# A change to a kernel

A Trainium2 kernel in raw Bass. Each change is traced through the code before it is run; then its result is given, and at the end why.

## The inputs

From the reference program:

~~~python
kernel_name = 'mk_xattn_ffn_d1_seqx_r4_61f9c6'
~~~

The reference program's inputs, by name, type and shape:

~~~text
x: float32 [4, 1024, 256]
ctx_1024: float32 [4, 77, 256]
L0_xattn_Wq: float32 [256, 256]
L0_xattn_bq: float32 [256]
L0_xattn_Wk: float32 [256, 256]
L0_xattn_bk: float32 [256]
L0_xattn_Wv: float32 [256, 256]
L0_xattn_bv: float32 [256]
L0_xattn_Wo: float32 [256, 256]
L0_xattn_bo: float32 [256]
L0_ffn_w_fc: float32 [1024, 256]
L0_ffn_b_fc: float32 [1024]
L0_ffn_w_proj: float32 [256, 1024]
L0_ffn_b_proj: float32 [256]
~~~

## The kernel

This version passes the check below. Parts that the changes do not touch are left out, as marked.

~~~python
from contextlib import ExitStack
import concourse.bass as bass
from concourse import mybir
ALU = mybir.AluOpType
ACT = mybir.ActivationFunctionType
AX = mybir.AxisListType
F32 = mybir.dt.float32
BF16 = mybir.dt.bfloat16
I32 = mybir.dt.int32
P = 128
T = 512
S = T // P
EPS = 1e-5
TINY = 2.0 ** -126
EXP_MASK = 0x7F800000
MAGIC = 1.5 * 2.0 ** (23 - 3)
MAGIC_BF = 1.5 * 2.0 ** (7 - 3)
class Tile:
    def __init__(self, i, off):
        self.i, self.off = i, off
        self.n = 2 * i + off
        self.u = off % 2
        self.pair = i + off // 2
    @property
    def next(self):
        return Tile(self.i, self.off + 1)
    @property
    def prev(self):
        return Tile(self.i, self.off - 1)
    def at(self, d):
        return Tile(self.i, self.off + d)
class Near:
    def __init__(self, t, last):
        n = t.off if isinstance(t.i, int) else 2
        self.b2, self.b1, self.a1, self.a2 = n >= 2, n >= 1, n < last, n < last - 1
tile = Tile
def wait(eng, sem, value):
    if isinstance(value, int) and value <= 0:
        return
    eng.wait_ge(sem, value)
def wait_apart(eng, sem, value, passed):
    wait(eng, sem, value)
    if not isinstance(value, int):
        eng.sem_inc(passed, 1)
def by_block(v, mag):
    vb = v.rearrange("p (b k) -> p b k", k=32)
    return vb, mag.unsqueeze(2).to_broadcast([P, vb.shape[1], 32])
def add_magic(v, mag):
    vb, mb = by_block(v, mag)
    return vb, vb, mb, ALU.add
def sub_magic(v, mag, dst):
    vb, mb = by_block(v, mag)
    return dst.rearrange("p (b k) -> p b k", k=32), vb, mb, ALU.subtract
def xattn_ffn(nc, x, ctx_in, Wq, bq, Wk, bk, Wv, bv, Wo, bo, w_fc, b_fc, w_proj, b_proj, out):
    B, SEQ, D = x.shape
    KEYS = ctx_in.shape[1]
    H, DH = 16, 16
    HID = w_fc.shape[0]
    KC = D // P
    G = 2
    PAIRS = H // 2
    MAIN = 64
    SLOT = 16
    KP = MAIN + SLOT
    REST = KEYS - MAIN
    MC = HID // P
    NT = B * SEQ // T
    NB = D // 32
    assert (D, H * DH, T * 2, KC, MC) == (256, D, SEQ, 2, 8) and 0 < REST <= SLOT
    x_t = x.rearrange("b s d -> (b s) d").rearrange("(t p s) d -> t p s d", p=P, s=S)
    out_t = out.rearrange("b s d -> (b s) d").rearrange("(t p s) d -> t p s d", p=P, s=S)
    ctx_rows = ctx_in.rearrange("b k d -> (b k) d")
    CR = B * KEYS
    CONSTS = 10
    es = ExitStack()
    with es:
        def sb(name, shape, dt=F32):
            return es.enter_context(nc.sbuf_tensor(name, shape, dt))
        def sem(name):
            return es.enter_context(nc.semaphore(name))
# ... lines 81 to 135 left out
        def early(cols):
            at[0] += cols
            return x1[:, at[0] - cols:at[0]]
# ... lines 139 to 151 left out
        xq = sb("xq", [P, S * D], BF16)
# ... lines 153 to 158 left out
        ps = es.enter_context(nc.psum_tensor("ps", [P, 8, 512], F32))
# ... lines 160 to 206 left out
        s_mx = sem("max_ready")
# ... lines 208 to 220 left out
        s_qt2 = sem("xq_step")
        s_xq = sem("xq_ready")
        s_xqT = sem("xq_transposed")
        s_xqTc = sem("xqT_copied")
        s_f1 = sem("ffn1_done")
# ... lines 226 to 238 left out
        V_BANK = (PVV, MI, MI + 1, MI)
        BY_POOL, BY_DVE = ((0, 1), (1, 2), (2, 3), (3, 4), (6, 7), (7, 8)), ((4, 5), (5, 6))
        LAST_F2 = 2
        LAST_BY_POOL, LAST_BY_DVE = ((0, 2), (6, 7)), ((2, 4), (4, 6), (7, 8))
        first = Tile(0, 0)
        def load_x(act, t):
            wait_apart(act, s_xn1, t.n - 1, s_past_act)
            wait_apart(act, s_xb, t.n - 1, s_past_act)
            act.dma_start(x_in[:, t.u, :, :], x_t[t.n, :, :, :]).then_inc(s_x[t.u], 16)
        def load_v(sp, b, g):
            for n, v in enumerate((v_main, v_rest)):
                sp.dma_start(v_st[:, g, n * P:(n + 1) * P], v[:, b, g * P:(g + 1) * P]).then_inc(s_vst[g], 16)
        def stack_q(sp, t):
            wait_apart(sp, s_sa, 10 * (t.n - 1), s_past_sp)
            for r, (q, ready) in enumerate(((q_hi, s_qhi), (q_lo, s_qlo), (q_hi, s_qhi))):
                if r < 2:
                    wait_apart(sp, ready, 2 * t.n + 2, s_past_sp)
                for jj in range(4):
                    sp.dma_start(stack[32 * r:32 * r + 32, t.u, jj:PAIRS:4, :],
                                 q[32 * jj:32 * jj + 32, :, :]).then_inc(s_qst[t.u], 16)
        def stack_max(sp, t):
            wait_apart(sp, s_mTc, t.n + 1, s_past_sp)
            sp.dma_start(stack[96:98, t.u, :, :], maxT[:, :]).then_inc(s_mst[t.u], 16)
        QDMA, MDMA = 12 * 16, 16
        def sp_step(sp, t):
            near = Near(t, NT - 1)
            if near.a1:
                stack_q(sp, t.at(1))
            if near.a1 and t.u == 1:
                wait_apart(sp, s_pv, 10 * t.n + 5, s_past_sp)
                load_v(sp, t.pair + 1, 0)
            if near.a1:
                stack_max(sp, t.at(1))
            if near.a1 and t.u == 1:
                wait_apart(sp, s_pv, 10 * t.n + 10, s_past_sp)
                load_v(sp, t.pair + 1, 1)
        def pe_ffn1(pe, t, lo, hi):
            for m in range(lo, hi):
                wait(pe, s_gelu, 8 * t.n + m - 3)
                for k in range(KC):
                    i = nc.tensor.matmul(ps[:, m % 4, :], wfT[:, k, m, :], xqT[:, k, bass.ds(t.n * T, T)],
                                         start=(k == 0), stop=(k == KC - 1))
                i.then_inc(s_f1, 1)
        def pe_amaxT(pe, t):
            wait(pe, s_am, t.n + 1)
            wait(pe, s_pt, 3 * t.n - 2)
            for s in range(S):
                i = nc.tensor.transpose(ps[:, 4, s * P:(s + 1) * P], amax[:, s * P:(s + 1) * P], ident[:, :])
            i.then_inc(s_at, 1)
        def pe_magic(pe, t):
            wait(pe, s_pa, t.n + 1)
            wait(pe, s_mb, t.n)
            for s in range(S):
                i = nc.tensor.matmul(ps[:, 5, s * P:(s + 1) * P],
                                     pow_all[:, s, :], magic_eye[:, :],
                                     start=True, stop=True)
            i.then_inc(s_mr, 1)
        def pe_ffn2(pe, t, s):
            is_last = isinstance(t.n, int) and t.n == NT - 1
            if s == 0:
                wait(pe, s_addp, len(BY_POOL) * t.n + len(LAST_BY_POOL if is_last else BY_POOL))
                wait(pe, s_addd, len(BY_DVE) * t.n + len(LAST_BY_DVE if is_last else BY_DVE))
                if is_last:
                    wait(pe, s_gelu, MC * NT)
                else:
                    wait(pe, s_y, t.n)
            tok = slice(s * P, (s + 1) * P)
            dst = ps[:, (LAST_F2 if is_last else 6) + s // 2, (s % 2) * D:(s % 2) * D + D]
            for m in range(MC):
                nc.tensor.matmul(dst, hq[:, t.u, m, tok], wpT[:, m, :], start=(m == 0), stop=False)
            i = nc.tensor.matmul(dst, mag_hid[:, t.u, tok], neg_wsum[:, :], start=False, stop=True)
            if s == S - 1 or (is_last and s == 1):
                i.then_inc(s_f2, 1)
        def pe_step2(pe, t):
            near = Near(t, NT - 1)
            for s in range(S):
                if near.a2:
                    pe_ffn1(pe, t.at(2), 2 * s, 2 * s + 2)
                if near.b1:
                    pe_ffn2(pe, t.at(-1), s)
                if near.b1 and not near.b2 and s == 1:
                    wait(pe, s_mb, 2)
                    pe_xqT(pe, Tile(0, NT - 1), 16 * NT)
                if near.a1 and s == S - 2:
                    pe_amaxT(pe, t.at(1))
            if near.b1 and not near.b2:
                wait(pe, s_xqTc, NT)
            if near.a1:
                pe_magic(pe, t.at(1))
        def phase2_tensor(pe):
            t, last = Tile(0, 0), Tile(0, NT - 1)
            pe.wait_ge(s_exp, 10 * NT)
            pe.wait_ge(s_wc, 2)
            pe_ffn1(pe, t, 0, 2)
            pe.wait_ge(s_att, 2 * NT)
            pe_ffn1(pe, t, 2, 4)
            pe.wait_ge(s_x1, NT - 1)
            for s in range(S):
                pe_wo(pe, last, s)
            pe_ffn1(pe, t, 4, MC)
            pe.wait_ge(s_xqTc, NT - 2)
            pe_xqT(pe, last.prev, 16 * NT)
            pe_ffn1(pe, t.next, 0, 4)
            pe_amaxT(pe, t)
            pe_ffn1(pe, t.next, 4, MC)
            pe.wait_ge(s_xqTc, NT - 1)
            pe_magic(pe, t)
            pe.wait_ge(s_x1, NT)
            pe.wait_ge(s_ws, 1)
            steps(pe, pe_step2)
            for s in range(S):
                pe_ffn2(pe, last, s)
        def act_gelu(act, t, lo, hi):
            for m in range(lo, hi):
                wait(act, s_f1, 8 * t.n + m + 1)
                for parts, done in ((BY_POOL, s_addp), (BY_DVE, s_addd)):
                    for n, (lo, hi) in enumerate(parts):
                        if lo == m:
                            wait(act, done, len(parts) * (t.n - 2) + n + 1)
                nc.scalar.activation(hid[:, t.u, m, :], ps[:, m % 4, :], ACT.Gelu, bias=b_hid[:, m:m + 1]).then_inc(s_gelu, 1)
        def act_pow(act, t):
            wait(act, s_pt, 3 * t.n + 3)
            wait(act, s_mr, t.n)
            nc.scalar.activation(pow_all[:, :, :].rearrange("p s (b q) -> p s b q", q=4),
                                 pow_tok[:, :].rearrange("p (s b) -> p s b", s=S).unsqueeze(3).to_broadcast([P, S, 32, 4]), ACT.Copy).then_inc(s_pa, 1)
        def act_mag(act, t):
            wait(act, s_mr, t.n + 1)
            wait(act, s_f2, t.n - 1)
            nc.scalar.activation(mag_hid[:, t.u, :], ps[:, 5, :], ACT.Copy).then_inc(s_mb, 1)
        def act_step2(act, t):
            near = Near(t, NT - 1)
            if near.a2:
                act_gelu(act, t.at(2), 0, 6)
            if near.b1 and not near.b2:
                act_xqT(act, Tile(0, NT - 1))
            if near.a1:
                act_pow(act, t.at(1))
            if near.a2:
                act_gelu(act, t.at(2), 6, 8)
            if near.a1:
                act_mag(act, t.at(1))
        def phase2_scalar(act):
            t, last = Tile(0, 0), Tile(0, NT - 1)
            for s in range(S):
                act_xn2(act, last.prev, s)
            act.wait_ge(s_pv, 10 * NT)
            act_gelu(act, t, 0, MC)
            act_xqT(act, last.prev)
            act_gelu(act, t.next, 0, MC)
            act_pow(act, t)
            act_mag(act, t)
            for s in range(S):
                act_xn2(act, last, s)
            steps(act, act_step2)
        def dve_amax(dve, t):
            wait(dve, s_gelu, 8 * t.n + MC)
            wait(dve, s_at, t.n)
            nc.vector.tensor_reduce(amax, hid[:, t.u, :, :].rearrange("p m n -> p n m"), AX.X, ALU.max,
                                    apply_absolute_value=True).then_inc(s_am, 1)
        def dve_pow(dve, t):
            wait(dve, s_at, t.n + 1)
            wait(dve, s_pa, t.n)
            nc.vector.tensor_reduce(pow_tok[:, :], ps[:, 4, :].rearrange("p (b q) -> p b q", q=4),
                                    AX.X, ALU.max).then_inc(s_pt, 1)
            wait(dve, s_pt, 3 * t.n + 1)
            nc.vector.tensor_scalar(pow_tok[:, :], pow_tok[:, :], TINY, None, ALU.max).then_inc(s_pt, 1)
            wait(dve, s_pt, 3 * t.n + 2)
            nc.vector.tensor_scalar(pow_tok[:, :].bitcast(I32), pow_tok[:, :].bitcast(I32), EXP_MASK, None,
                                    ALU.bitwise_and).then_inc(s_pt, 1)
        def quantise_hid(eng, engine, t, lo, hi, done):
            wait(eng, s_mb, t.n + 1)
            wait(eng, s_f2, t.n - 1)
            engine.tensor_tensor(hq[:, t.u, lo:hi, :], hid[:, t.u, lo:hi, :],
                                 mag_hid[:, t.u, :].unsqueeze(1).to_broadcast([P, hi - lo, T]), ALU.add).then_inc(done, 1)
        def dve_y(dve, t):
            wait(dve, s_f2, t.n + 1)
            wait(dve, s_x1b, t.n + 1)
            wait(dve, s_out[t.u], 16 * (t.pair + 1))
            nc.vector.tensor_tensor(y[:, t.u, :, :].rearrange("p s d -> p (s d)"),
                                    ps[:, 6:8, :].rearrange("p b n -> p (b n)"),
                                    x1[:, bass.ds(t.n * (S * D), S * D)], ALU.add).then_inc(s_y, 1)
        def dve_step2(dve, t):
            near = Near(t, NT - 1)
            if near.b2:
                dve_y(dve, t.at(-2))
            if near.a1:
                dve_amax(dve, t.at(1))
            else:
                x1_bp(nc.vector, t.at(-1))
            for lo, hi in BY_DVE if near.a1 else LAST_BY_DVE:
                quantise_hid(dve, nc.vector, t, lo, hi, s_addd)
            if near.a1:
                dve_pow(dve, t.at(1))
            if not near.b1:
                dve_amax2(dve, Tile(0, NT - 1))
        def phase2_vector(dve):
            last = Tile(0, NT - 1)
            dve.wait_ge(s_wc, 4)
            with nc.allow_low_precision(reason="the sums have at most 8 bits"):
                nc.vector.tensor_reduce(neg_wsum[:, :], wpT[:, :, :].rearrange("p m d -> p d m"), AX.X, ALU.add,
                                        negate=True).then_inc(s_ws, 1)
            dve_amax2(dve, last.prev)
            dve_x1(dve, last)
            dve_ln2_stats(dve, last)
            dve_amax(dve, Tile(0, 0))
            dve_pow(dve, Tile(0, 0))
            steps(dve, dve_step2)
            dve_y(dve, last.prev)
            x1_bp(nc.vector, last)
            for h in range(2):
                dve.wait_ge(s_f2, NT + h)
                dve.wait_ge(s_x1b, NT)
                dve.wait_ge(s_out[1], 16 * (NT // 2))
                nc.vector.tensor_tensor(y[:, 1, 2 * h:2 * h + 2, :].rearrange("p s d -> p (s d)"), ps[:, LAST_F2 + h, :],
                                        x1[:, ((NT - 1) * S + 2 * h) * D:((NT - 1) * S + 2 * h + 2) * D],
                                        ALU.add).then_inc(s_y, 1)
        def x1_bp(engine, t):
            engine.tensor_tensor(x1[:, bass.ds(t.n * (S * D), S * D)].rearrange("p (s d) -> p s d", d=D),
                                 x1[:, bass.ds(t.n * (S * D), S * D)].rearrange("p (s d) -> p s d", d=D),
                                 bp_all[:, :].unsqueeze(1).to_broadcast([P, S, D]), ALU.add).then_inc(s_x1b, 1)
        def pool_step2(pool, t):
            for lo, hi in BY_POOL if Near(t, NT - 1).a1 else LAST_BY_POOL:
                quantise_hid(pool, nc.gpsimd, t, lo, hi, s_addp)
            near = Near(t, NT - 1)
            if not near.b1:
                pool_xq(pool, Tile(0, NT - 1))
        def phase2_sync(sp):
            with sp.Fori(0, NT // 2 - 1) as i:
                for off in range(2):
                    t = tile(i, off)
                    wait_apart(sp, s_y, t.n + 1, s_past_sp)
                    sp.dma_start(out_t[t.n, :, :, :], y[:, t.u, :, :]).then_inc(s_out[t.u], 16)
            sp.wait_ge(s_y, NT - 1)
            sp.dma_start(out_t[NT - 2, :, :, :], y[:, 0, :, :]).then_inc(s_out[0], 16)
            for h in range(2):
                sp.wait_ge(s_y, NT + h)
                sp.dma_start(out_t[NT - 1, :, 2 * h:2 * h + 2, :], y[:, 1, 2 * h:2 * h + 2, :]).then_inc(s_out[1], 16)
            sp.wait_ge(s_out[0], 16 * (NT // 2 + 1))
            sp.wait_ge(s_out[1], 16 * (NT // 2 + 2))
        def steps(eng, step):
            step(eng, Tile(0, 0))
            step(eng, Tile(0, 1))
            with eng.Fori(0, NT // 2 - 2) as i:
                step(eng, Tile(i, 2))
                step(eng, Tile(i, 3))
            step(eng, Tile(0, NT - 2))
            step(eng, Tile(0, NT - 1))
        block = es.enter_context(nc.Block())
        @block.sync
        def _(sp):
            def load_w(n, w):
                sp.dma_start(w_nat[:, n, :, :], w.rearrange("(o p) d -> p o d", p=P)).then_inc(s_w[n], 16)
            sp.dma_start(ctx_nat[:, 0:2, :], ctx_rows[0:2 * P, :].rearrange("(c p) d -> p c d", p=P)).then_inc(s_ctx, 16)
            sp.dma_start(ctx_nat[0:CR - 2 * P, 2, :], ctx_rows[2 * P:CR, :]).then_inc(s_ctx, 16)
            sp.dma_start(x_in[:, 0, :, :], x_t[0, :, :, :]).then_inc(s_x[0], 16)
            load_w(0, Wk)
            load_w(2, Wq)
            for n, b in enumerate((bq, bk)):
                for g in range(G):
                    sp.dma_start(b_qk[:, n, g:g + 1], b[g * P:(g + 1) * P].rearrange("(p o) -> p o", o=1)).then_inc(s_bqk, 16)
            load_w(1, Wv)
            for k in range(KC):
                sp.dma_start(bv_nat[:, k:k + 1], bv[k * P:(k + 1) * P].rearrange("(p o) -> p o", o=1)).then_inc(s_bv, 16)
            sp.dma_start(x_in[:, 1, :, :], x_t[1, :, :, :]).then_inc(s_x[1], 16)
            load_w(3, Wo)
            sp.dma_start(bo_all[:, :], bo.partition_broadcast(P)).then_inc(s_bias, 16)
            sp.dma_start(wf_nat[:, :], w_fc.rearrange("(p m) d -> p (m d)", m=MC)).then_inc(s_wf, 16)
            sp.dma_start(wp_nat[:, :].rearrange("p (o n) -> p o n", o=2),
                         w_proj.rearrange("(o p) n -> p o n", p=P)).then_inc(s_wp, 16)
            sp.dma_start(bp_all[:, :], b_proj.partition_broadcast(P)).then_inc(s_bias, 16)
            sp.dma_start(b_hid[:, :], b_fc.rearrange("(p m) -> p m", m=MC)).then_inc(s_bias, 16)
            for u in range(2):
                sp.sem_inc(s_out[u], 16)
            stack_q(sp, first)
            stack_max(sp, first)
            steps(sp, sp_step)
            phase2_sync(sp)
        def rstd(pool, t, mv, dst, bias, step, done):
            wait(pool, step, 3 * t.n + 3)
            wait(pool, s_xn1 if mv is mv1 else s_xn2, t.n)
            nc.gpsimd.tensor_tensor(dst[:, :], mv[:, :, 1], neg_half[:, :], ALU.pow).then_inc(done, 1)
            wait(pool, done, 2 * t.n + 1)
            nc.gpsimd.tensor_tensor(bias[:, :], mv[:, :, 0], dst[:, :], ALU.mult).then_inc(done, 1)
        def add_bo(pool, t):
            wait(pool, s_x[t.u], 16 * (t.pair + 1))
            wait(pool, s_x1, t.n - 1)
            nc.gpsimd.tensor_tensor(x_bo[:, t.u, :, :], x_in[:, t.u, :, :],
                                    bo_all[:, :].unsqueeze(1).to_broadcast([P, S, D]), ALU.add).then_inc(s_xb, 1)
        def pool_xq(pool, t):
            wait(pool, s_qt2, 5 * t.n + 4)
            nc.gpsimd.tensor_tensor(*add_magic(xn2[:, :], mag2[:, :])).then_inc(s_qt2, 1)
            wait(pool, s_qt2, 5 * t.n + 5)
            nc.gpsimd.tensor_tensor(*sub_magic(xn2[:, :], mag2[:, :], xq[:, :])).then_inc(s_xq, 1)
        def quantise_weights(pool, n):
            w, dst = ((wf_nat, wf_q), (wp_nat, wp_q))[n]
            pool.wait_ge(s_tw, 4)
            pool.wait_ge(s_wqs, 5 * n + 4)
            nc.gpsimd.tensor_tensor(*add_magic(w, wf_mag[:, :])).then_inc(s_wqs, 1)
            pool.wait_ge(s_wqs, 5 * n + 5)
            nc.gpsimd.tensor_tensor(*sub_magic(w, wf_mag[:, :], dst)).then_inc(s_wq, 1)
        def pool_step(pool, t):
            near = Near(t, NT - 1)
            if near.a2:
                rstd(pool, t.at(2), mv1, rstd1, bias1, s_ln1, s_rs1)
            if near.b2:
                pool_xq(pool, t.at(-2))
                if near.a1:
                    x1_bp(nc.gpsimd, t.at(-2))
            if near.a1:
                add_bo(pool, t.at(1))
            if not near.b2:
                quantise_weights(pool, t.off)
            if near.b1:
                rstd(pool, t.at(-1), mv2, rstd2, bias2, s_ln2, s_rs2)
            if not near.a1:
                x1_bp(nc.gpsimd, t.at(-2))
        @block.gpsimd
        def _(pool):
            g = nc.gpsimd
            g.memset(ident[:, :], 0.0).then_inc(s_eye, 1)
            g.memset(ident_bf[:, :], 0.0).then_inc(s_eye, 1)
            g.memset(magic_eye[:, :], 0.0).then_inc(s_eye, 1)
            g.memset(neg_half[:, :], -0.5).then_inc(s_const, 1)
            for n, (m, v) in enumerate(((ident, 1.0), (ident_bf, 1.0), (magic_eye, MAGIC_BF))):
                pool.wait_ge(s_eye, 3 + n)
                g.affine_select(out=m[:, :], in_=m[:, :], compare_op=ALU.not_equal, fill=v, base=0,
                                pattern=[[-1, P]], channel_multiplier=1).then_inc(s_eye, 1)
            g.memset(head_mask[:, :], 1.0).then_inc(s_const, 1)
            g.memset(one_rest[:, :], 1.0).then_inc(s_const, 1)
            pool.wait_ge(s_const, 3)
            g.affine_select(out=head_mask[:, :], in_=head_mask[:, :], compare_op=ALU.is_ge, fill=0.0, base=0,
                            pattern=[[-DH, 8]], channel_multiplier=1).then_inc(s_const, 1)
            rest = one_rest[:, :].rearrange("p (j c) -> p j c", c=2 * DH)
            g.affine_select(out=rest, in_=rest, compare_op=ALU.is_ge, fill=0.0, base=0,
                            pattern=[[-2 * SLOT, 4], [0, 2 * DH]], channel_multiplier=1).then_inc(s_const, 1)
            pool.wait_ge(s_const, 5)
            g.affine_select(out=head_mask[:, :], in_=head_mask[:, :], compare_op=ALU.is_ge, fill=0.0, base=DH - 1,
                            pattern=[[DH, 8]], channel_multiplier=-1).then_inc(s_const, 1)
            g.affine_select(out=rest, in_=rest, compare_op=ALU.is_ge, fill=0.0, base=2 * REST - 1,
                            pattern=[[2 * SLOT, 4], [0, 2 * DH]], channel_multiplier=-1).then_inc(s_const, 1)
            g.memset(move[:, :, :], 0.0).then_inc(s_const, 1)
            g.memset(ctx_rest[:, :, :, :], 0.0).then_inc(s_const, 1)
            pool.wait_ge(s_const, 9)
            g.memset(k_all[:, :, :, 2 * KEYS:].rearrange("p b j k -> p (b j) k"), 0.0).then_inc(s_const, 1)
            pool.wait_ge(s_const, CONSTS)
            rstd(pool, first, mv1, rstd1, bias1, s_ln1, s_rs1)
            rstd(pool, first.next, mv1, rstd1, bias1, s_ln1, s_rs1)
            pool.wait_ge(s_bo, 1)
            add_bo(pool, first)
            steps(pool, pool_step)
            last = Tile(0, NT - 1)
            pool_xq(pool, last.prev)
            rstd(pool, last, mv2, rstd2, bias2, s_ln2, s_rs2)
            steps(pool, pool_step2)
        def pe_xT(pe, t):
            wait(pe, s_xn1, t.n + 1)
            wait(pe, s_qlo, 2 * t.n)
            wait(pe, s_x1, t.n - 2)
            for k in range(KC):
                for s in range(S):
                    i = nc.tensor.transpose(ps[:, MI + k, s * P:(s + 1) * P], xn1[:, s, k * P:(k + 1) * P], ident[:, :])
                i.then_inc(s_xT, 1)
        def pe_q(pe, t, g, k):
            wait(pe, s_xTc, 2 * t.n + 2)
            i = nc.tensor.matmul(ps[:, MI + g, :], wT[:, 2, k, g * P:(g + 1) * P], xnT[:, k, :],
                                 start=(k == 0), stop=(k == KC - 1))
            if k == KC - 1:
                i.then_inc(s_q, 1)
        def pe_q_but_last(pe, t):
            for g, k in ((0, 0), (0, 1), (1, 0)):
                pe_q(pe, t, g, k)
        def pe_max_scores(pe, t, n):
            s, g, f = n // 4, n // 2 % 2, n % 2
            if n == 0:
                wait(pe, s_qhi, 2 * t.n + 2)
                wait(pe, s_kblk, G * (t.n // 2 + 1) if isinstance(t.n, int) and t.n < 3 else G * B)
                wait(pe, s_mTc, t.n)
            wait(pe, s_mx, 16 * t.n + n - 1)
            if n == 1:
                wait(pe, s_xqTc, t.n - 3)
            nc.tensor.matmul(ps[:, SB0 + f, 0:4 * KEYS], q_hi[:, g, s * P:(s + 1) * P],
                             kblk[:, t.pair, g, 2 * f:2 * f + 2, 0:2 * KEYS], start=True, stop=True).then_inc(s_sb, 1)
        def pe_maxT(pe, t):
            wait(pe, s_mx, 16 * t.n + 16)
            for s in range(S):
                i = nc.tensor.transpose(ps_bf[0:H, SB0, s * P:(s + 1) * P], neg_max[:, s, :], ident_bf[:, :])
            i.then_inc(s_mT, 1)
        def pe_scores(pe, t, n):
            g, j = n // 5, n % 5
            if n == 0:
                wait(pe, s_kr, t.pair + 1)
                wait(pe, s_qst[t.u], QDMA * (t.pair + 1))
                wait(pe, s_mst[t.u], MDMA * (t.pair + 1))
            wait(pe, s_exp, 10 * t.n + n - 1)
            if j == 0:
                for jj in range(4):
                    i = nc.tensor.matmul(ps[32 * jj:32 * jj + 32, SA0 + n % 2, :], k_rest[:, 4 * g + jj, :],
                                         stack[0:98, t.u, 4 * g + jj, :], start=True, stop=True)
            else:
                i = nc.tensor.matmul(ps[:, SA0 + n % 2, :], k_all[0:98, t.pair, 4 * g + j - 1, 0:2 * MAIN],
                                     stack[0:98, t.u, 4 * g + j - 1, :], start=True, stop=True)
            i.then_inc(s_sa, 1)
        def pe_pv(pe, t, n, ones):
            g, j = n // 5, n % 5
            if j == 0:
                if not ones:
                    wait(pe, s_vst[g], 32 * t.pair)
                    wait(pe, s_att, 2 * t.n + g)
                    wait(pe, s_exp, 10 * t.n + n + 1)
                i = nc.tensor.matmul(ps[:, PVV + ones, :], one_rest[:, :] if ones else v_st[:, g, P:2 * P],
                                     prob[:, 0, :], start=True, stop=False)
            else:
                if not ones:
                    wait(pe, s_exp, 10 * t.n + n + 1)
                q = slice(32 * (j - 1), 32 * j)
                i = nc.tensor.matmul(ps[q, PVV + ones, :], one_main[:, :] if ones else v_st[:, g, q],
                                     prob[:, j, :], start=False, stop=True)
            if ones:
                i.then_inc(s_pv, 1)
        def pe_wo(pe, t, s, q_read=0):
            if s == 0:
                wait(pe, s_att, 2 * t.n + 2)
                wait(pe, s_qlo, q_read)
            for g in range(G):
                i = nc.tensor.matmul(ps[:, MI + s // 2, (s % 2) * D:(s % 2) * D + D],
                                     attnT[t.u][:, g, s * P:(s + 1) * P], wT[:, 3, g, :],
                                     start=(g == 0), stop=(g == G - 1))
            if s == S - 1:
                i.then_inc(s_wo, 1)
        def pe_xqT(pe, t, mx_read):
            wait(pe, s_xq, t.n + 1)
            wait(pe, s_mx, mx_read)
            for k in range(KC):
                for s in range(S):
                    i = nc.tensor.transpose(ps_bf[:, SB0 + 1, k * T + s * P:k * T + (s + 1) * P],
                                            xq[:, s * D + k * P:s * D + (k + 1) * P], ident_bf[:, :])
            i.then_inc(s_xqT, 1)
        def pe_ffn_weights(pe, n):
            pe.wait_ge(s_wq, n + 1)
            pe.wait_ge(s_mTc, NT)
            pe.wait_ge(s_xqTc, NT - 3)
            for f in range(2):
                if n:
                    pe.wait_ge(s_wc, 2)
                for m in range(8):
                    if n == 0:
                        src = wf_q.rearrange("p (m d) -> p m d", m=MC)[:, m, f * P:(f + 1) * P]
                    else:
                        src = wp_q.rearrange("p (o r m) -> p o m r", o=2, m=MC)[:, m % 2, 4 * f + m // 2, :]
                    i = nc.tensor.transpose(ps_bf[:, SB0 + f, m * P:(m + 1) * P], src, ident_bf[:, :])
                i.then_inc(s_wt, 1)
        def pe_step(pe, t):
            near = Near(t, NT - 1)
            def scores(*n):
                for m in n:
                    pe_scores(pe, t, m)
            def max_units(*units):
                if near.a1:
                    for unit in units:
                        pe_max_scores(pe, t.at(1), unit)
            def products(n, between=()):
                pe_pv(pe, t, n, 0)
                max_units(*between)
                pe_pv(pe, t, n, 1)
            scores(0, 1)
            if not near.b2:
                pe.wait_ge(s_sel, 1 + t.off)
            if near.a1:
# ... lines 707 to 755 left out
            if not near.a1:
                pe.wait_ge(s_wc, 4)
            if near.b2:
                pe_xqT(pe, t.at(-2), 16 * (t.n + 2) if near.a1 else 16 * NT)
            if near.a2:
                pe_q_but_last(pe, t.at(2))
        def pe_wT(pe, n, bank, read):
            pe.wait_ge(s_w[n], 16)
            wait(pe, s_cw, read)
            for k in range(KC):
                for o in range(2):
                    i = nc.tensor.transpose(ps[:, bank, (2 * k + o) * P:(2 * k + o + 1) * P],
                                            w_nat[:, n, o, k * P:(k + 1) * P], ident[:, :])
            i.then_inc(s_tw, 1)
        def pe_move_k(pe, j):
            g, jj = j // 4, j % 4
            wait(pe, s_kall, 2 * (j - 1))
            nc.tensor.matmul(ps[0:96, j % 2, 0:CR], move[:, jj, 0:96], kT_hi[:, g, :], start=True, stop=False)
            nc.tensor.matmul(ps[0:96, j % 2, 0:CR], move[:, jj, 64:160], kT_lo[:, g, :], start=False, stop=True).then_inc(s_k3, 1)
        def pe_v(pe, b, parts=(0, 1)):
            wait(pe, s_cv, 4 * (b + 1))
            wait(pe, s_vn, 2 * (b - 1))
            for n in parts:
                c = (ctx_main, ctx_rest)[n]
                dst = ps[:, V_BANK[b], n * D:(n + 1) * D]
                for k in range(KC):
                    i = nc.tensor.matmul(dst, c[:, k, b, :], wT[:, 1, k, :], start=(k == 0), stop=(k == KC - 1))
            if n == 1:
                i.then_inc(s_v, 1)
        @block.tensor
        def _(pe):
            pe.wait_ge(s_eye, 6)
            pe.wait_ge(s_ctx, 32)
            for k in range(KC):
                for c in range(3):
                    r = min(P, CR - c * P)
                    i = nc.tensor.transpose(ps[:, 4 + k, c * P:c * P + r], ctx_nat[0:r, c, k * P:(k + 1) * P], ident[0:r, 0:r])
                i.then_inc(s_tc, 1)
            pe_wT(pe, 0, 0, 0)
            pe_wT(pe, 2, 1, 0)
            pe.wait_ge(s_cc, 2)
            pe.wait_ge(s_cw, 1)
            for g in range(G):
                for k in range(KC):
                    i = nc.tensor.matmul(ps[:, 2 + g, 0:CR], wT[:, 0, k, g * P:(g + 1) * P], ctxT[:, k, :],
                                         start=(k == 0), stop=(k == KC - 1))
                i.then_inc(s_k, 1)
                if g == 0:
                    pe_xT(pe, first)
            pe.wait_ge(s_cw, 2)
            pe_wT(pe, 1, 0, 1)
            pe_wT(pe, 3, 1, 2)
            pe_q_but_last(pe, first)
            pe.wait_ge(s_mv, 2)
            pe.wait_ge(s_cw, 4)
            pe.wait_ge(s_klo, G)
            pe_move_k(pe, 0)
            pe_q(pe, first, 1, 1)
            pe_move_k(pe, 1)
            pe.wait_ge(s_bva, 1)
            for k in range(KC):
                i = nc.tensor.matmul(ps[:, PVV + 1, 0:D], bv_all[:, k, :], wT[:, 3, k, :], start=(k == 0), stop=(k == KC - 1))
            i.then_inc(s_bvo, 1)
            for n in range(16):
                pe_max_scores(pe, first, n)
                if n < 6:
                    pe_move_k(pe, n + 2)
                if n in (6, 9):
                    pe_v(pe, 0, (n // 9,))
                if n == 11:
                    pe_xT(pe, first.next)
            pe_maxT(pe, first)
            pe_q_but_last(pe, first.next)
            pe.wait_ge(s_vn, 2)
            pe.wait_ge(s_kall, 2 * PAIRS)
            pe.wait_ge(s_sel, 1)
            steps(pe, pe_step)
            phase2_tensor(pe)
        def act_xT(act, t, k):
            wait(act, s_q, 2 * t.n)
            wait(act, s_xT, 2 * t.n + k + 1)
            nc.scalar.activation(xnT[:, k, :], ps[:, MI + k, :], ACT.Copy).then_inc(s_xTc, 1)
        def act_qhi(act, t, g):
            wait(act, s_q, 2 * t.n + g + 1)
            if g == 0:
                wait(act, s_sb, 16 * t.n)
                prev_stacked(act, t)
            nc.scalar.activation(q_hi[:, g, :], ps[:, MI + g, :], ACT.Identity,
                                 bias=b_qk[:, 0, g:g + 1]).then_inc(s_qhi, 1)
        def prev_stacked(eng, t):
            if isinstance(t.n, int) and t.n == 0:
                return
            u = 1 - t.u
            wait(eng, s_qst[u], QDMA * (t.pair + t.u))
        def act_maxT(act, t):
            wait(act, s_mT, t.n + 1)
            if not (isinstance(t.n, int) and t.n == 0):
                wait(act, s_mst[1 - t.u], MDMA * (t.pair + t.u))
            nc.scalar.activation(maxT[:, :], ps_bf[0:H, SB0, 0:T], ACT.Copy).then_inc(s_mTc, 1)
        def act_exp(act, t, n):
            wait(act, s_sa, 10 * t.n + n + 1)
            wait(act, s_pv, 10 * t.n + n - 4)
            nc.scalar.activation(prob[:, n % 5, :], ps[:, SA0 + n % 2, :], ACT.Exp, scale=DH ** -0.5).then_inc(s_exp, 1)
        def act_rsum(act, t, g):
            wait(act, s_pv, 10 * t.n + 5 * (g + 1))
            wait(act, s_rsum, 2 * t.n + g)
            nc.scalar.activation(ln_sum[:, :], ps[:, PVV + 1, :], ACT.Ln).then_inc(s_ln, 1)
            wait(act, s_ln, 2 * t.n + g + 1)
            wait(act, s_att, 2 * t.n + g - 1)
            nc.scalar.activation(rsum[:, g, :], ln_sum[:, :], ACT.Exp, scale=-1.0).then_inc(s_rsum, 1)
        def act_xqT(act, t):
            wait(act, s_xqT, t.n + 1)
            nc.scalar.activation(xqT[:, :, bass.ds(t.n * T, T)], ps_bf[:, SB0 + 1, :].rearrange("p (k n) -> p k n", k=KC),
                                 ACT.Copy).then_inc(s_xqTc, 1)
        def act_xn1(act, t, s):
            if s == 0:
                wait(act, s_rs1, 2 * t.n + 2)
                wait(act, s_xT, 2 * t.n)
            i = nc.scalar.activation(xn1[:, s, :], x_in[:, t.u, s, :], ACT.Identity, bias=bias1[:, s:s + 1],
                                     scale=rstd1[:, s:s + 1])
            if s == S - 1:
                i.then_inc(s_xn1, 1)
        def act_xn2(act, t, s):
            if s == 0:
                wait_apart(act, s_rs2, 2 * t.n + 2, s_past_act)
                wait_apart(act, s_xq, t.n, s_past_act)
            i = nc.scalar.activation(xn2[:, s * D:(s + 1) * D], x1[:, bass.ds(t.n * (S * D) + s * D, D)], ACT.Identity,
                                     bias=bias2[:, s:s + 1], scale=rstd2[:, s:s + 1])
            if s == S - 1:
                i.then_inc(s_xn2, 1)
        def act_k_rest(act, b):
            nc.scalar.activation(k_rest[:, :, :], k_all[:, b, :, 2 * MAIN:], ACT.Copy).then_inc(s_kr, 1)
        def act_max_rows(b):
            nc.scalar.activation(k_all[96:98, b:b + 2, :, 0:2 * KEYS].rearrange("p b j (k i) -> p (b j) k i", i=2),
                                 ident[96:98, 96:98].unsqueeze(1).unsqueeze(1).to_broadcast([2, 2 * PAIRS, KEYS, 2]),
                                 ACT.Copy).then_inc(s_sel, 1)
        def act_ctx(b):
            for k in range(KC):
                rows = ctxT[:, k, b * KEYS:(b + 1) * KEYS]
                nc.scalar.activation(ctx_main[:, k, b, :].rearrange("p (n i) -> p n i", i=2),
                                     rows[:, 0:MAIN].unsqueeze(2).to_broadcast([P, MAIN, 2]), ACT.Copy).then_inc(s_cv, 1)
                dst = ctx_rest[:, k, b, :].rearrange("p (j n i) -> p j n i", j=4, i=2)
                nc.scalar.activation(dst[:, :, 0:REST, :],
                                     rows[:, MAIN:].unsqueeze(1).unsqueeze(3).to_broadcast([P, 4, REST, 2]),
                                     ACT.Copy).then_inc(s_cv, 1)
        def act_ffn_weights(act, n):
            for f in range(2):
                act.wait_ge(s_wt, 2 * n + f + 1)
                dst = wpT[:, 4 * f:4 * (f + 1), :] if n else wfT[:, f, :, :]
                nc.scalar.activation(dst.rearrange("p a b -> p (a b)"), ps_bf[:, SB0 + f, :], ACT.Copy).then_inc(s_wc, 1)
        def act_step(act, t):
            near = Near(t, NT - 1)
            act_exp(act, t, 0)
            act_exp(act, t, 1)
            if near.a2:
                load_x(act, t.at(2))
            if near.a1:
                act_qhi(act, t.at(1), 0)
                act_qhi(act, t.at(1), 1)
            if near.b2:
                act_xn2(act, t.at(-2), 0)
            if not near.a1:
                act_ffn_weights(act, 0)
            for n in range(2, 10):
                act_exp(act, t, n)
                if not near.b1 and 2 <= n < 5:
                    act_ctx(n - 1)
                if not near.b1 and n == 7:
                    act_max_rows(2)
                if not near.a1 and n == 7:
                    act_ffn_weights(act, 1)
                if near.b2 and 2 <= n < 5:
                    act_xn2(act, t.at(-2), n - 1)
                if n == 5:
                    act_rsum(act, t, 0)
                    if near.a1 and t.u == 1:
                        act_k_rest(act, t.pair + 1)
                    if near.a2:
                        for s in range(S):
                            act_xn1(act, t.at(2), s)
                if near.a2 and n == 8:
                    for k in range(KC):
                        act_xT(act, t.at(2), k)
            if near.a1:
                act_maxT(act, t.at(1))
            act_rsum(act, t, 1)
            if near.b2:
                act_xqT(act, t.at(-2))
        @block.scalar
        def _(act):
            act.preload_act_table_set("natural_log_exp_and_others")
            act.wait_ge(s_eye, 4)
            act_max_rows(0)
            for k in range(KC):
                act.wait_ge(s_tc, k + 1)
                nc.scalar.activation(ctxT[:, k, :], ps[:, 4 + k, 0:CR], ACT.Copy).then_inc(s_cc, 1)
            def act_wT(n, made):
                act.wait_ge(s_tw, made)
                nc.scalar.activation(wT[:, n, :, :].rearrange("p k d -> p (k d)"), ps[:, (made - 1) % 2, :],
                                     ACT.Copy).then_inc(s_cw, 1)
            act_wT(0, 1)
            act_wT(2, 2)
            for s in range(S):
                act_xn1(act, first, s)
            act.wait_ge(s_bqk, 16 * 2 * G)
            def act_khi(g):
                act.wait_ge(s_k, g + 1)
                nc.scalar.activation(kT_hi[:, g, :], ps[:, 2 + g, 0:CR], ACT.Identity, bias=b_qk[:, 1, g:g + 1]).then_inc(s_khi, 1)
            act_khi(0)
            for k in range(KC):
                act_xT(act, first, k)
            act_khi(1)
            act_wT(1, 3)
            act_wT(3, 4)
            act.wait_ge(s_const, CONSTS)
            act.wait_ge(s_cc, 2)
            act_ctx(0)
            act_qhi(act, first, 0)
            act.wait_ge(s_one, 2)
            for j in range(PAIRS):
                if j == 1:
                    act_qhi(act, first, 1)
                if j == 6:
                    for s in range(S):
                        act_xn1(act, first.next, s)
                act.wait_ge(s_k3, j + 1)
                for i in range(2):
                    nc.scalar.activation(k_all[0:96, :, j, i:2 * KEYS:2],
                                         ps[0:96, j % 2, 0:CR].rearrange("p (b k) -> p b k", b=B),
                                         ACT.Copy, scale=pair_head[0:96, i:i + 1]).then_inc(s_kall, 1)
            for k in range(KC):
                act_xT(act, first.next, k)
            act_maxT(act, first)
            wait(act, s_kall, 2 * PAIRS)
            wait(act, s_sel, 1)
            act_k_rest(act, 0)
            steps(act, act_step)
            phase2_scalar(act)
        def dve_stats(dve, t, src, st, mv, step):
            wait_apart(dve, s_rs1 if mv is mv1 else s_rs2, 2 * t.n, s_past_dve)
            for s in range(S):
                i = nc.vector.bn_stats(st[:, s, :], src(s))
            i.then_inc(step, 1)
            wait_apart(dve, step, 3 * t.n + 1, s_past_dve)
            for s in range(S):
                i = nc.vector.bn_aggr(mv[:, s, :], st[:, s, :])
            i.then_inc(step, 1)
            wait(dve, step, 3 * t.n + 2)
            nc.vector.tensor_scalar(mv[:, :, 0], mv[:, :, 0], -1.0, None, ALU.mult)
            nc.vector.tensor_scalar(mv[:, :, 1], mv[:, :, 1], EPS, None, ALU.add).then_inc(step, 1)
        def dve_ln1_stats(dve, t):
            wait(dve, s_x[t.u], 16 * (t.pair + 1))
            dve_stats(dve, t, lambda s: x_in[:, t.u, s, :], stats1, mv1, s_ln1)
        def dve_x1(dve, t):
            wait(dve, s_wo, t.n + 1)
            wait(dve, s_xb, t.n + 1)
            nc.vector.tensor_tensor(x1[:, bass.ds(t.n * (S * D), S * D)],
                                    ps[:, MI:MI + 2, :].rearrange("p b n -> p (b n)"),
                                    x_bo[:, t.u, :, :].rearrange("p s d -> p (s d)"), ALU.add).then_inc(s_x1, 1)
        def dve_ln2_stats(dve, t):
            wait_apart(dve, s_x1, t.n + 1, s_past_dve)
            dve_stats(dve, t, lambda s: x1[:, bass.ds(t.n * (S * D) + s * D, D)], stats2, mv2, s_ln2)
        def dve_amax2(dve, t):
            wait(dve, s_xn2, t.n + 1)
            wait(dve, s_xq, t.n)
            magic(dve, xn2[:, :], mag2[:, :], s_qt2, 5 * t.n)
        def magic(dve, v, mag, step, base):
            nc.vector.tensor_reduce(mag, v.rearrange("p (b k) -> p b k", k=32), AX.X, ALU.max,
                                    apply_absolute_value=True).then_inc(step, 1)
            wait(dve, step, base + 1)
            nc.vector.tensor_scalar(mag, mag, TINY, None, ALU.max).then_inc(step, 1)
            wait(dve, step, base + 2)
            nc.vector.tensor_scalar(mag.bitcast(I32), mag.bitcast(I32), EXP_MASK, None, ALU.bitwise_and).then_inc(step, 1)
            wait(dve, step, base + 3)
            nc.vector.tensor_scalar(mag, mag, MAGIC, None, ALU.mult).then_inc(step, 1)
        def dve_qlo(dve, t):
            for g in range(G):
                wait(dve, s_qhi, 2 * t.n + g + 1)
                if g == 0:
                    prev_stacked(dve, t)
                nc.vector.scalar_tensor_tensor(q_lo[:, g, :], ps[:, MI + g, :], b_qk[:, 0, g:g + 1], q_hi[:, g, :],
                                               ALU.add, ALU.subtract).then_inc(s_qlo, 1)
        def dve_max(dve, t, n):
            s, g, f = n // 4, n // 2 % 2, n % 2
            wait(dve, s_sb, 16 * t.n + n + 1)
            if n == 0:
                wait(dve, s_mT, t.n)
            h = 8 * g + 4 * f
            nc.vector.tensor_reduce(neg_max[:, s, :].rearrange("p (i j) -> p j i", i=2)[:, h // 2:h // 2 + 2, :],
                                    ps[:, SB0 + f, 0:4 * KEYS].rearrange("p (j k i) -> p j i k", j=2, i=2),
                                    AX.X, ALU.max, negate=True).then_inc(s_mx, 1)
        def dve_attn(dve, t, g):
            wait(dve, s_rsum, 2 * t.n + g + 1)
            wait(dve, s_wo, t.n - 1)
            nc.vector.tensor_tensor(attnT[t.u][:, g, :], ps[:, PVV, :], rsum[:, g, :], ALU.mult).then_inc(s_att, 1)
        def block_k(b):
            for g in range(G):
                mask = head_mask[:, :].rearrange("p (j i) -> p j i", i=2).unsqueeze(3).to_broadcast([P, 4, 2, KEYS])
                src = kT_hi[:, g, b * KEYS:(b + 1) * KEYS].unsqueeze(1).unsqueeze(1).to_broadcast([P, 4, 2, KEYS])
                dst = kblk[:, b, g, :, :].rearrange("p j (k i) -> p j i k", i=2)
                nc.vector.tensor_tensor(dst, src, mask, ALU.mult).then_inc(s_kblk, 1)
        def diagonal_v(dve, b):
            dve.wait_ge(s_v, b + 1)
            for n, ones in enumerate((one_main, one_rest)):
                w = ones.shape[1]
                dst = v_st[:, :, n * P:(n + 1) * P] if b == 0 else (v_main, v_rest)[n][:, b, :].rearrange("p (g c) -> p g c", g=G)
                nc.vector.tensor_tensor(dst.rearrange("p g (r c) -> p g r c", c=w),
                                        ps[:, V_BANK[b], n * D:(n + 1) * D].rearrange("p (g r c) -> p g r c", g=G, c=w),
                                        ones[:, :].unsqueeze(1).unsqueeze(1).to_broadcast([P, G, P // w, w]),
                                        ALU.mult).then_inc(s_vn, 1)
        def dve_step(dve, t):
# ... lines 1067 to 1076 left out
            if near.a1:
                for m in range(4, 6):
                    dve_max(dve, t.at(1), m)
            if near.b2 and near.a1:
                dve_amax2(dve, t.at(-2))
            if not near.b1:
# ... lines 1083 to 1088 left out
            if near.a1:
                dve_max(dve, t.at(1), 7)
            if not near.b2:
                block_k(t.off + 1)
            if near.b1:
# ... lines 1094 to 1100 left out
            if not near.b1:
                weights_magic(dve, 1)
            elif not near.b2:
                block_k(3)
        def weights_magic(dve, n):
            dve.wait_ge((s_wf, s_wp)[n], 16)
            wait(dve, s_wq, n)
            magic(dve, (wf_nat, wp_nat)[n], wf_mag[:, :], s_wqs, 5 * n)
        @block.vector
        def _(dve):
            dve_ln1_stats(dve, first)
            dve.wait_ge(s_const, CONSTS)
            nc.vector.tensor_reduce(parity[:, :], ident[:, :].rearrange("p (c i) -> p i c", i=2), AX.X, ALU.max).then_inc(s_one, 1)
            nc.vector.tensor_reduce(pair_head[:, :], head_mask[:, :].rearrange("p (j i) -> p i j", i=2), AX.X, ALU.max).then_inc(s_one, 1)
            dve.wait_ge(s_one, 2)
            nc.vector.tensor_copy(one_main[:, :].rearrange("p (i d) -> p i d", i=2),
                                  parity[:, :].unsqueeze(2).to_broadcast([P, 2, DH])).then_inc(s_one, 1)
            rest = one_rest[:, :].rearrange("p (j i d) -> p j i d", i=2, d=DH)
            nc.vector.tensor_tensor(rest, rest, parity[:, :].unsqueeze(1).unsqueeze(3).to_broadcast([P, 4, 2, DH]),
                                    ALU.mult).then_inc(s_one, 1)
            eyes = ident_bf[:, :].rearrange("p (j c) -> p j c", j=4)
            nc.vector.tensor_copy(move[:, :, 0:64].rearrange("p j (r c) -> p j r c", r=2),
                                  eyes.unsqueeze(2).to_broadcast([P, 4, 2, 32])).then_inc(s_mv, 1)
            nc.vector.tensor_copy(move[:, :, 128:160], eyes).then_inc(s_mv, 1)
            dve.wait_ge(s_bv, 16 * KC)
            nc.vector.tensor_copy(bv_all[:, :, :], bv_nat[:, :].unsqueeze(2).to_broadcast([P, KC, P])).then_inc(s_bva, 1)
            dve.wait_ge(s_bqk, 16 * 2 * G)
            for g in range(G):
                dve.wait_ge(s_khi, g + 1)
                nc.vector.scalar_tensor_tensor(kT_lo[:, g, :], ps[:, 2 + g, 0:CR], b_qk[:, 1, g:g + 1], kT_hi[:, g, :],
                                               ALU.add, ALU.subtract).then_inc(s_klo, 1)
            block_k(0)
            dve_ln1_stats(dve, first.next)
            dve_qlo(dve, first)
            for n in range(16):
                dve_max(dve, first, n)
                if n == 3:
                    dve.wait_ge(s_bias, 16 * 3)
                    dve.wait_ge(s_bvo, 1)
                    nc.vector.tensor_tensor(bo_all[:, :], bo_all[:, :], ps[:, PVV + 1, 0:D], ALU.add).then_inc(s_bo, 1)
                if n == 11:
                    dve.wait_ge(s_one, 4)
                    diagonal_v(dve, 0)
            weights_magic(dve, 0)
            steps(dve, dve_step)
            phase2_vector(dve)
_INS = ["x", "ctx_1024", "L0_xattn_Wq", "L0_xattn_bq", "L0_xattn_Wk", "L0_xattn_bk", "L0_xattn_Wv", "L0_xattn_bv",
        "L0_xattn_Wo", "L0_xattn_bo", "L0_ffn_w_fc", "L0_ffn_b_fc", "L0_ffn_w_proj", "L0_ffn_b_proj"]
def kernel(**inputs):
# ... lines 1150 to 1155 left out
    for name in _INS:
        a = _np.ascontiguousarray(inputs[name])
        arrays[f"in_{name}_dram"] = a
        args.append(nc.dram_tensor(f"in_{name}_dram", a.shape, _mybir.dt.from_np(a.dtype), kind="ExternalInput").ap())
    args.append(nc.dram_tensor("out_dram", (4, 1024, 256), _mybir.dt.float32, kind="ExternalOutput").ap())
# ... lines 1161 to 1164 left out
~~~

## The check

Each version is built for the chip and then run in the instruction-level simulator with its race detector on. The run must end, and the outputs must be finite and agree with the reference within bounds. A version can fail by a data race, a semaphore race, a deadlock, NaN or inf, wrong values, a read of memory that it has not written, or a refusal by the build. The simulator fills memory that was never written with NaN and refuses most reads of bytes that still belong to an earlier tile.

## Change 1, to the kernel above

~~~diff
--- before.py
+++ after.py
@@ -383,6 +383,7 @@
                 act_xn2(act, last.prev, s)
             act.wait_ge(s_pv, 10 * NT)
             act_gelu(act, t, 0, MC)
+            act_xqT(act, last.prev.prev)
             act_xqT(act, last.prev)
             act_gelu(act, t.next, 0, MC)
             act_pow(act, t)
@@ -587,6 +588,7 @@
             add_bo(pool, first)
             steps(pool, pool_step)
             last = Tile(0, NT - 1)
+            pool.wait_ge(s_xqT, NT - 2)
             pool_xq(pool, last.prev)
             rstd(pool, last, mv2, rstd2, bias2, s_ln2, s_rs2)
             steps(pool, pool_step2)
@@ -939,7 +941,7 @@
             if near.a1:
                 act_maxT(act, t.at(1))
             act_rsum(act, t, 1)
-            if near.b2:
+            if near.b2 and near.a1:
                 act_xqT(act, t.at(-2))
         @block.scalar
         def _(act):
~~~

### Trace

1. The diff by hunk.
 - Hunk 1, `phase2_scalar`: adds `act_xqT(act, last.prev.prev)` after `act_gelu(act, t, 0, MC)`. It touches PSUM bank SB0+1, one slice of `xqT`, a wait on `s_xqT` and an increment of `s_xqTc`.
 - Hunk 2, Pool body: adds `pool.wait_ge(s_xqT, NT - 2)` before `pool_xq(pool, last.prev)`, which writes `xn2` and `xq`.
 - Hunk 3, `act_step`: the closing `act_xqT(act, t.at(-2))` now also needs `near.a1`.

2. Counts. NT = 4·1024/512 = 8. `steps` runs offsets 0 and 1, a loop with offsets 2 and 3 (tiles 2 to 5), then 6 and 7. `Near` with last = 7 gives a1 false only at offset 7. The old copies were of tiles 0 to 5, at steps 2 to 7. The new phase 1 copies tiles 0 to 4, so `s_xqTc` ends at 5. `last.prev.prev` is Tile(0,5), with slice 2560 to 3072 and wait `s_xqT` >= 6. It brings `s_xqTc` to 6, tile 6 to 7 and tile 7 to 8. None is lost or doubled.

3. Do waits on `s_xqTc` in phase 1 starve? `pe_max_scores` for tile 7 needs 7-3 = 4. `pe_ffn_weights` needs NT-3 = 5, and tile 4 is copied at the end of ACT step 6. Both are met. Parts of `pe_step` and `dve_step` are left out, so an unseen wait there is not judged.

4. Does PE in phase 2 deadlock against the later copy? PE needs `s_xqTc` >= NT-2 = 6 only after `pe_ffn1(pe, t, 4, MC)`. The ACT copy stands behind eight Gelu activations of tile 0, which need `s_f1` 1 to 8. PE issues all eight groups first; they need `s_gelu` up to 7-3 = 4, which come from those same Gelus. The remaining PE waits in between are `s_exp` 80, `s_att` 16, `s_x1` 7 and those in `pe_wo`, and none depends on the moved copy. The copy then finds `s_xqT` at 6, because `pe_xqT` of tile 5 ends PE step 7. No cycle arises here.

5. Can bank SB0+1 be overwritten before ACT reads it? Between `pe_xqT` of tile 5 and the wait for 6, PE writes banks 0 to 3 (`m % 4`) and MI, MI+1. The constants' lines are left out. The release waits (`s_exp` before banks 0 and 1, `s_att` before 2 and 3, `s_x1` NT before 6 and 7, `s_xqTc` NT-1 before 5) fit SA0=0, PVV=2, SB0=4, MI=6. Bank 5 is then next written by `pe_xqT(last.prev)`, behind `s_xqTc` 6. DVE meanwhile reads MI in `dve_x1`, so bank 5 sees no collision.

6. `xq` has a single buffer. Formerly, tile 6's overwrite followed the reading of tile 5 through ACT order: `act_xqT(5)` waited for `s_xqT` 6, then `act_xn2(6)`, then `dve_amax2(6)`, then `s_qt2` 34 for Pool. Now `act_xn2(6)` precedes that copy, and the chain no longer proves that PE has read `xq`. Is the gap open? Pool now waits for `s_xqT` >= 6 directly. `pe_xqT` increments once, on its last transpose, and the Trainium skill's TensorE page says matmuls complete in program order, so six means that all reads of tile 5 are over. The suspicion falls.

7. Can Pool's wait hang? PE reaches `pe_xqT(5)` after `s_wc` 4, `s_xq` 6 and `s_mx` 128. Pool supplies `s_xq` 6 in its step 7, before the new wait; its step-7 `rstd(6)` and `x1_bp` also precede it. What stands behind it, `pool_xq(6)` and `rstd(7)`, feeds only phase 2. `s_xqT` cannot reach 7 until `s_xq` 7, which is Pool's own later work, so the wait is met by one known sequence of increments.

8. Earlier `act_xn2(6)`: it writes `xn2` behind `s_xq` 6 (Pool's last read for tile 5) and reads `rstd2` behind `s_rs2` 14. `dve_amax2(6)` rewrites `mag2` behind `s_xq` 6. Tile 7 keeps the old chain, since `act_xn2(last)` follows `act_xqT(last.prev)`.

9. Readers of `xqT` tile 5: `pe_ffn1` for tile 5 runs inside `steps(pe, pe_step2)`, long after PE's wait for 6. Tiles 0 and 1, used earlier, were covered by the wait for 5. Later, `act_xqT(6)` needs `s_xqT` 7, which PE gives before `ffn1` of tile 1; `s_gelu` 8 is already posted by then.

10. The copy uses existing operand forms, and no storage is added. The riskiest access is Pool's write of `xq` for tile 6, closed by `pool.wait_ge(s_xqT, NT - 2)`. No fault is found in the printed lines; the forecast is a pass.

Verdict before the run: it passes the check (chance of passing: 93 in 100).

### Result

The version passed the check.

## Why change 1 passed

A near version failed with a data race:

~~~text
RaceCondition: Single-core race (core 0)
WRITE(xq) without proper synchronization with prior op READ(xq) which is PE instruction #733, but this WRITE is only synchronized with PE instructions through #732.
Prior Instruction I-1823 :  PE Matmult wait:S[max_ready]>=128 out=[dt.bfloat16@ps_set+5120:[[8192, 128], [1, 128]]] in=[dt.bfloat16@ident_bf_set:[[128, 128], [1, 128]], dt.bfloat16@xq_set:[[1024, 128], [1, 128]]] start_tensor_calc=True stop_tensor_calc=True is_transpose=True tile_size=(128, 128) tile_position=(0, 0) 
[cut]
~~~

From that version to this one:

~~~diff
--- before.py
+++ after.py
@@ -589,4 +589,5 @@
             steps(pool, pool_step)
             last = Tile(0, NT - 1)
+            pool.wait_ge(s_xqT, NT - 2)
             pool_xq(pool, last.prev)
             rstd(pool, last, mv2, rstd2, bias2, s_ln2, s_rs2)
~~~

`xq` has one buffer. `pe_xqT` reads it for tile 5 and `pool_xq(pool, last.prev)` overwrites it for tile 6. In the kernel before the change the order was indirect: `act_xqT` of tile 5 waited for `s_xqT` 6 at the end of `act_step`, `act_xn2(act, last.prev, s)` followed on the same queue, then `dve_amax2` waited on `s_xn2`, and Pool waited on `s_qt2`. Change 1 moves that copy behind `act_xn2` and eight Gelus, so the chain no longer carries PE's reads.

The added `pool.wait_ge(s_xqT, NT - 2)` is 8 - 2 = 6. `pe_xqT` increments once, on the last of its transposes, and the Trainium skill's TensorE page says matmuls complete in program order, so six means that every read of tile 5 is over.

The near version differs only by that line. Its message names a write of `xq` against a PE transpose that reads `xq` and waits for `max_ready` >= 128, which is 16·8, the `16 * NT` passed by `pe_step` at the last tile; other calls of `pe_xqT` pass the same value, so it fits tile 5 but does not single it out. The write was ordered with PE only through #732, while the read is #733. The checker's rule, from the message, is that the write must be synchronised with that prior read.

On a chip. No chip run of this version is shown, and a pass in the simulator leaves that open.

The trace in hindsight. The forecast was right. Step 6 decided it: it found the lost chain through `act_xqT`, `act_xn2`, `dve_amax2` and `s_qt2`, and closed it with Pool's direct wait. Steps 4 and 7 rightly showed that neither the moved copy nor the new wait can hang. One list in step 4 is incomplete: it calls `s_exp` 80, `s_att` 16, `s_x1` 7 and those in `pe_wo` the remaining PE waits, but `phase2_tensor` also has `pe.wait_ge(s_wc, 2)`. That wait is harmless, because `pe_step` has already waited for `s_wc` 4 at the last tile. The pass settles, for the simulator, the doubt about left-out waits on `s_xqTc` in step 3 and the bank reuse in step 5, which inferred SB0 = 4 and MI = 6 because the constants are not printed; the message's offset 5120 agrees with SB0 = 4 and says nothing of MI, since bank 5 in 2-byte elements starts at 5·1024 = 5120.

To carry over. When a copy that waits on a producer is moved later on its queue, list the single-buffer overwrites that were ordered only through that wait, and check that each still has a wait that covers the reads, direct or through a chain.
